# A change to a kernel

A Trainium2 kernel in Tile. Each change is traced through the code before it is run; then its result is given, and at the end why.

## The inputs

The reference program's inputs, by name, type and shape:

~~~text
x: float32 [4, 512, 288]
cond_1152: float32 [4, 288]
L0_cond_P: float32 [288, 64]
L0_cond_W: float32 [2016, 288]
L0_cond_b: float32 [2016]
L1_cond_W_qkv: float32 [288, 864]
L1_cond_b_qkv: float32 [864]
L1_cond_W_proj: float32 [288, 288]
L1_cond_b_proj: float32 [288]
L1_cond_W_fc1: float32 [288, 1152]
L1_cond_b_fc1: float32 [1152]
L1_cond_W_fc2: float32 [1152, 288]
L1_cond_b_fc2: float32 [288]
L1_cond_W_ada: float32 [288, 1728]
L1_cond_b_ada: float32 [1728]
L2_cond_w_qkv: float32 [288, 864]
L2_cond_b_qkv: float32 [864]
L2_cond_w_proj: float32 [288, 288]
L2_cond_b_proj: float32 [288]
L2_cond_qn_g: float32 [18]
L2_cond_qn_b: float32 [18]
L2_cond_kn_g: float32 [18]
L2_cond_kn_b: float32 [18]
L2_cond_w1: float32 [288, 1152]
L2_cond_b1: float32 [1152]
L2_cond_w2: float32 [1152, 288]
L2_cond_b2: float32 [288]
L2_cond_w_ada: float32 [288, 1728]
L2_cond_b_ada: float32 [1728]
L3_cond_w_adaln: float32 [288, 1728]
L3_cond_b_adaln: float32 [1728]
L3_cond_w_qkv: float32 [288, 864]
L3_cond_b_qkv: float32 [864]
L3_cond_w_proj: float32 [288, 288]
L3_cond_b_proj: float32 [288]
L3_cond_w_gate: float32 [288, 4]
L3_cond_w1: float32 [4, 288, 1152]
L3_cond_b1: float32 [4, 1152]
L3_cond_w2: float32 [4, 1152, 288]
L3_cond_b2: float32 [4, 288]
~~~

## The kernel

This version passes the check below. Parts that the changes do not touch are left out, as marked.

~~~python
import itertools
from contextlib import ExitStack
import concourse.bass as bass
import concourse.tile as tile
from concourse import mybir
from concourse._compat import with_exitstack
from concourse.masks import make_identity
F32 = mybir.dt.float32
AF = mybir.ActivationFunctionType
ALU = mybir.AluOpType
AX = mybir.AxisListType
PSUM = bass.MemoryType.PSUM
B, T, C = 4, 512, 288
NT = 4
KC, KP = 3, 96
H, HD, HS = 16, 18, 32
NG = 4
FF = 1152
NF = FF // 128
NE = 4
D = 64
NSK = D * (D - 1) // 2
SQUARINGS = 16
ORDER = 10
SCALE = HD ** -0.5
DIAG = 1e-30
@with_exitstack
def cond_seq_kernel(ctx: ExitStack, tc: tile.TileContext, a: dict, out: bass.AP):
    nc = tc.nc
    dma = nc.sync.dma_start
    ctx.enter_context(nc.allow_non_contiguous_dma(reason="small vectors and padded heads"))
    const = ctx.enter_context(tc.tile_pool(name="const", bufs=1))
    wattn = ctx.enter_context(tc.tile_pool(name="wattn", bufs=2))
    wmlp = ctx.enter_context(tc.tile_pool(name="wmlp", bufs=1))
    ps = ctx.enter_context(tc.tile_pool(name="ps", bufs=2, space=PSUM))
    def pmm(name):
        return ps.tile([128, 512], F32, tag="mm", name=name)
    def pbig(name):
        return ps.tile([128, 2, 512], F32, tag="big", name=name)
    def pacc(name):
        return ps.tile([128, 512], F32, tag="acc", name=name)
    def row(v):
        return v.rearrange("(o n) -> o n", o=1)
    P_in = const.tile([KP, KC, D], F32, name="P_in")
    dma(P_in, a["L0_cond_P"].rearrange("(k p) d -> p k d", p=KP))
    cond = const.tile([B, C], F32, name="cond")
    nc.scalar.dma_start(cond, a["cond_1152"])
    x = []
    for b in range(B):
        xb = const.tile([128, NT, C], F32, name=f"x{b}")
        nc.scalar.dma_start(xb, a["x"][b].rearrange("(p j) c -> p j c", j=NT))
        x.append(xb)
    ident = const.tile([128, 128], F32, name="ident")
    make_identity(nc, ident)
    ones = const.tile([1, 128], F32, name="ones")
    nc.gpsimd.memset(ones, 1.0)
    eps6 = const.tile([128, 1], F32, name="eps6")
    nc.gpsimd.memset(eps6, 1e-6)
    eps5 = const.tile([128, 1], F32, name="eps5")
    nc.gpsimd.memset(eps5, 1e-5)
    bcast = const.tile([H, NG, 128], F32, name="bcast")
# ... lines 62 to 68 left out
    sumsel = const.tile([128, NG, H], F32, name="sumsel")
# ... lines 70 to 76 left out
    ones18 = const.tile([128, 1], F32, name="ones18")
    nc.vector.tensor_reduce(ones18, sumsel[:, 0, 0:4], AX.X, ALU.add)
    def head_mask(t, width, val):
        nc.gpsimd.memset(t, val)
        for base, mult in ((0, 1), (HD - 1, -1)):
            nc.gpsimd.affine_select(
                out=t, in_=t, compare_op=ALU.is_ge, fill=0.0, base=base,
                pattern=[[-mult * HS, 4], [0, width]], channel_multiplier=mult,
            )
    varsel = const.tile([128, 4, HS], F32, name="varsel")
    head_mask(varsel, HS, 1.0 / HD)
    def feat_tile(pool, name):
        t = pool.tile([KP + 1, KC, T], F32, name=name)
        nc.gpsimd.memset(t[KP:KP + 1, KC - 1, :], 1.0)
        return t
    hT = [feat_tile(const, f"hT{i}") for i in range(2)]
    def kk(k):
        return KP + 1 if k == KC - 1 else KP
    def mm_c(o, lhs, rhs):
        for k in range(KC):
            nc.tensor.matmul(o, lhs(k, kk(k)), rhs(k, kk(k)), start=(k == 0), stop=(k == KC - 1))
    WA, WM = [], []
    def load(t, src):
        tc.keep_in_program_order(dma(t, src))
    def load_attn(l, w_qkv, b_qkv, w_proj, b_proj):
        w_qkv, b_qkv, w_proj, b_proj = a[w_qkv], a[b_qkv], a[w_proj], a[b_proj]
        wqk = wattn.tile([KP + 1, KC, 2, H, HS], F32, tag="wqk", name=f"wqk{l}")
        nc.gpsimd.memset(wqk.rearrange("p k s h r -> p (k s h r)"), 0.0)
        nc.gpsimd.memset(wqk[KP:KP + 1, KC - 1, 1, :, HD:HD + 1], 1.0)
        wv = wattn.tile([KP + 1, KC, C], F32, tag="wv", name=f"wv{l}")
        wp = wattn.tile([128, NG, C], F32, tag="wp", name=f"wp{l}")
        nc.gpsimd.memset(wp, 0.0)
        for s in range(2):
            cols = slice(s * C, (s + 1) * C)
            for k in range(KC):
                load(wqk[0:KP, k, s, :, 0:HD],
                     w_qkv[k * KP:(k + 1) * KP, cols].rearrange("p (h d) -> p h d", d=HD))
            load(wqk[KP:KP + 1, KC - 1, s, :, 0:HD], row(b_qkv[cols]).rearrange("o (h d) -> o h d", d=HD))
        load(wv[0:KP], w_qkv[:, 2 * C:3 * C].rearrange("(k p) n -> p k n", p=KP))
        load(wv[KP:KP + 1, KC - 1, :], row(b_qkv[2 * C:3 * C]))
        w4 = w_proj.rearrange("(g h d) n -> h d g n", g=NG, d=HD)
        for h in range(4):
            load(wp[h * HS:h * HS + HD], w4[h])
        load(wp[HD:HD + 1, 0, :], row(b_proj))
        return wqk, wv, wp
    def load_mlp(l, w1, b1, w2, b2=None, pool=None):
        w1, b1, w2 = (a[v] if isinstance(v, str) else v for v in (w1, b1, w2))
        pool = pool or wmlp
        t1 = pool.tile([KP + 1, KC, FF], F32, tag="w1", name=f"w1_{l}")
        load(t1[0:KP], w1.rearrange("(k p) n -> p k n", p=KP))
        load(t1[KP:KP + 1, KC - 1, :], row(b1))
        t2 = pool.tile([128, NF, C], F32, tag="w2", name=f"w2_{l}")
# ... lines 129 to 131 left out
        t3 = pool.tile([1, C], F32, tag="b2", name=f"b2_{l}")
        load(t3, row(a[b2]))
        return t1, t2, t3
    sc = const.tile([B, C], F32, name="sc")
    nc.scalar.activation(sc, cond, AF.Silu)
    scT = const.tile([KP + 1, KC, B], F32, name="scT")
    nc.gpsimd.memset(scT[KP:KP + 1, KC - 1, :], 1.0)
    pt = pmm("p_sc")
    for k in range(KC):
        nc.tensor.transpose(pt[:KP, k * B:(k + 1) * B], sc[:, k * KP:(k + 1) * KP], ident[:B, :B])
    nc.vector.tensor_copy(scT[0:KP].rearrange("p k b -> p (k b)"), pt[:KP, :KC * B])
    modT = []
    grow = const.tile([6 * B, C], F32, name="grow")
    def to_featT(dst, b, src, scale=None, bias=None):
        for k in range(KC):
            p = pmm(f"p_t{b}_{k}")
            for j in range(NT):
                nc.tensor.transpose(p[:KP, j * 128:(j + 1) * 128], src[j][:, k * KP:(k + 1) * KP], ident)
            if scale is None:
                nc.scalar.copy(dst[0:KP, k, :], p[:KP, :])
            else:
                nc.scalar.activation(dst[0:KP, k, :], p[:KP, :], AF.Identity,
                                     bias=bias[:, k, b:b + 1], scale=scale[:, k, b:b + 1])
            yield
    with tc.tile_pool(name="l0", bufs=1) as l0, tc.tile_pool(name="l0w", bufs=2) as l0w, \
            tc.tile_pool(name="scratch", bufs=1, space=bass.MemoryType.DRAM) as scratch:
        X = l0.tile([D, 2 * D], F32, name="X")
        At = l0.tile([D, C], F32, name="At")
        Wt = l0.tile([D, D], F32, name="Wt")
        pt = pmm("p_G")
        for k in range(KC):
            nc.tensor.matmul(pt[:D, :D], P_in[:, k, :], P_in[:, k, :], start=(k == 0), stop=(k == KC - 1))
        nc.vector.scalar_tensor_tensor(X[:, :D], ident[:D, :D], DIAG, pt[:D, :D], ALU.mult, ALU.add)
        nc.vector.tensor_copy(X[:, D:], ident[:D, :D])
        pt = pmm("p_At")
        for k in range(KC):
            nc.tensor.transpose(pt[:D, k * KP:(k + 1) * KP], P_in[:, k, :], ident[:KP, :KP])
        nc.vector.tensor_copy(Wt, pt[:D, :D])
        nc.scalar.copy(At, pt[:D, :C])
        minus = l0.tile([D, D], F32, name="minus")
        nc.gpsimd.memset(minus, -1.0)
        nc.gpsimd.affine_select(out=minus, in_=minus, compare_op=ALU.is_gt, fill=0.0, base=0,
                                pattern=[[-1, D]], channel_multiplier=1)
        U = l0.tile([KP, KC, D], F32, name="U")
        QT = l0.tile([D, C], F32, name="QT")
        Fm = l0.tile([D, D], F32, name="Fm")
        Nm = l0.tile([D, D], F32, name="Nm")
        Rh = l0.tile([D, D], F32, name="Rh")
        Hs = l0.tile([D, D], F32, name="Hs")
        def to_all(name, i, src):
            p = pbig(name)[:D, 0, :src.shape[-1]]
            nc.tensor.matmul(p, ident[:D, i:i + 1].to_broadcast([D, D]), src, start=True, stop=True)
            return p
        dve = tc.keep_in_program_order
        def gram_step(i):
            bc = to_all(f"g_bc{i}", i, X[:, i:i + D + 1])
            rn = l0w.tile([D, 1], F32, tag="rn", name=f"rn{i}")
            dve(nc.vector.reciprocal(rn, bc[:, 0:1]))
            dve(nc.vector.scalar_tensor_tensor(Fm[:, i:i + 1], X[:, i:i + 1], rn, minus[:, i:i + 1],
                                               ALU.mult, ALU.mult))
            dve(nc.vector.scalar_tensor_tensor(X[:, i + 1:i + D + 1], bc[:, 1:], Fm[:, i:i + 1],
                                               X[:, i + 1:i + D + 1], ALU.mult, ALU.add))
            nc.scalar.activation(Nm[:, i:i + 1], bc[:, 0:1], AF.Sqrt, scale=0.25)
            nc.gpsimd.tensor_mul(Rh[:, i:i + 1], Fm[:, i:i + 1], Nm[:, i:i + 1])
        def sign_step(i):
# ... lines 197 to 201 left out
            st = l0w.tile([D, 4], F32, tag="st", name=f"st{i}")
# ... lines 203 to 208 left out
        def skew_and_exp():
            yield
            WT = l0.tile([KP + 1, KC, NSK + 1], F32, name="WT")
# ... lines 212 to 214 left out
            for g in range(4):
                wr = l0w.tile([126, 4, C], F32, tag="wr", name=f"wr{g}")
                dma(wr, wrows[g])
                for k in range(KC):
                    p = pmm(f"p_WT{g}_{k}")
                    for t in range(4):
                        nc.tensor.transpose(p[:KP, t * 126:(t + 1) * 126], wr[:, t, k * KP:(k + 1) * KP],
                                            ident[:126, :126])
                    nc.scalar.copy(WT[0:KP, k, 1 + g * 504:1 + (g + 1) * 504], p[:KP, :504])
                    yield
                    yield
            pv = pmm("p_v")
            for k in range(KC):
                for q in range(4):
                    nc.tensor.matmul(pv[q * 32:q * 32 + B, :504], scT[0:kk(k), k, :],
                                     WT[0:kk(k), k, 1 + q * 504:1 + (q + 1) * 504], start=(k == 0), stop=(k == KC - 1))
            vs = l0.tile([128, 504], F32, name="vs")
            vd = scratch.tile([B, NSK + 8], F32, name="vd")
            for q in range(4):
                r = slice(q * 32, q * 32 + B)
                nc.scalar.copy(vs[r, :], pv[r, :504])
                dma(vd[:, 1 + q * 504:1 + (q + 1) * 504], vs[r, :])
            yield
            up = l0.tile([128, 2, D], F32, name="up")
# ... lines 239 to 245 left out
            for h in range(2):
                r = slice(h * D, (h + 1) * D)
                nc.gpsimd.affine_select(out=up[r], in_=up[r], compare_op=ALU.is_gt, fill=0.0, base=0,
                                        pattern=[[0, 2], [1, D]], channel_multiplier=-1)
            for _ in range(2 * 20 - 1):
                yield
            pt = pmm("p_up")
            for n in range(2):
                for h in range(2):
                    r = slice(h * D, (h + 1) * D)
                    nc.tensor.matmul(pt[r, n * D:(n + 1) * D], up[r, n, :], ident[r, r], start=True, stop=True)
            yield
            S = l0.tile([128, 4, D], F32, name="S")
            Sf = S.rearrange("i m j -> i (m j)")
            dve(nc.vector.tensor_sub(Sf[:, :2 * D], up.rearrange("i n j -> i (n j)"), pt[:, :2 * D]))
            dve(nc.vector.tensor_scalar_mul(Sf[:, 2 * D:], Sf[:, :2 * D], -(0.5 ** SQUARINGS)))
            dve(nc.vector.tensor_scalar_mul(Sf[:, :2 * D], Sf[:, :2 * D], 0.5 ** SQUARINGS))
            yield
            def products(name, left, right):
                p = pacc(name)
                for m in range(4):
                    for h in range(2):
                        r = slice(h * D, (h + 1) * D)
                        nc.tensor.matmul(p[r, m * D:(m + 1) * D], left[r, (m + 2) % 4, :], right[r, m, :],
                                         start=True, stop=True)
                return p[:, :4 * D]
            E = S
            for n in range(ORDER, 1, -1):
                p = products(f"p_ser{n}", S, E)
                yield
                E = l0w.tile([128, 4, D], F32, tag="E", name=f"ser{n}")
# ... lines 277 to 279 left out
            for n in range(SQUARINGS):
                p = products(f"p_sq{n}", E, E)
                yield
                E2 = l0w.tile([128, 4, D], F32, tag="E", name=f"sq{n}")
                dve(nc.vector.scalar_tensor_tensor(E2.rearrange("i m j -> i (m j)"), E.rearrange("i m j -> i (m j)"),
                                                   2.0, p, ALU.mult, ALU.add))
                E = E2
                yield
            Eb = l0.tile([D, B, D], F32, name="Eb")
# ... lines 289 to 291 left out
        def modulations():
            md = l0.tile([128, C], F32, name="md")
            nc.gpsimd.memset(md, 0.0)
            was = {}
            def load(n):
                w, bias = (("L1_cond_W_ada", "L1_cond_b_ada"), ("L2_cond_w_ada", "L2_cond_b_ada"),
                           ("L3_cond_w_adaln", "L3_cond_b_adaln"))[n // 2]
                wa = was[n] = l0w.tile([KP + 1, KC, 3 * C], F32, tag="wa", name=f"wa{n}", bufs=2)
                cols = slice(n % 2 * 3 * C, (n % 2 + 1) * 3 * C)
                nc.scalar.dma_start(wa[0:KP], a[w][:, cols].rearrange("(k p) n -> p k n", p=KP))
                nc.scalar.dma_start(wa[KP:KP + 1, KC - 1, :], row(a[bias][cols]))
# ... lines 303 to 305 left out
            for n in range(6):
                l, half = divmod(n, 2)
                if half == 0:
                    mt = const.tile([KP, 4, KC, B], F32, name=f"modT{l}")
                    gr = l0w.tile([B, 2, C], F32, tag="gr", name=f"gr{l}", bufs=1)
                p = pmm(f"p_mod{n}")
                for k in range(KC):
                    for s in range(3):
                        nc.tensor.matmul(p[s * 32:s * 32 + B, :C], scT[0:kk(k), k, :],
                                         was[n][0:kk(k), k, s * C:(s + 1) * C], start=(k == 0), stop=(k == KC - 1))
                for s in range(2):
                    q = (2 * half + s) * 32
                    nc.scalar.copy(md[q:q + B], p[s * 32:s * 32 + B, :C])
                nc.scalar.copy(gr[:, half, :], p[64:64 + B, :C])
                dma(grow[(n * B):(n + 1) * B, :], gr[:, half, :])
                yield
                if n + 2 < 6:
                    load(n + 2)
                yield
                if half:
                    pt = pmm(f"p_modT{l}")
                    for k in range(KC):
                        nc.tensor.transpose(pt[:KP, k * 128:(k + 1) * 128], md[:, k * KP:(k + 1) * KP], ident)
                    nc.scalar.copy(mt, pt[:KP, :KC * 128].rearrange("p (k s r) -> p s k r", k=KC, r=32)[:, :, :, :B])
                    for s in (1, 3):
                        nc.gpsimd.tensor_scalar_add(mt[:, s], mt[:, s], 1.0)
                    modT.append(mt)
                yield
        def featT():
            for b in range(B):
                t = l0.tile([KP, KC, T], F32, name=f"xT{b}")
                xT.append(t)
                for _ in to_featT(t, b, [x[b][:, j, :] for j in range(NT)]):
                    yield
        Rm, xT = [], []
# ... lines 341 to 356 left out
        E = Rm[0]
        dg = l0.tile([D, 4], F32, name="dg")
        norm, rnorm, sign4 = (dg[:, n:n + 1] for n in range(3))
        junk = l0.tile([D, D], F32, name="junk")
        nc.vector.scalar_tensor_tensor(junk, Nm, 2.0, ident[:D, :D], ALU.mult, ALU.mult, accum_out=norm)
        nc.vector.reciprocal(rnorm, norm)
        pt = pmm("p_E")
        nc.tensor.transpose(pt[:D, :D], X[:, D:], ident[:D, :D])
        Em = l0.tile([D, D], F32, name="Em")
        nc.scalar.copy(Em, pt[:D, :D])
        pt = pmm("p_Q")
        nc.tensor.matmul(pt[:D, :C], Em, At, start=True, stop=True)
        nc.vector.tensor_scalar_mul(QT, pt[:D, :C], rnorm)
        pt = pmm("p_U")
        for k in range(KC):
            nc.tensor.transpose(pt[:KP, k * D:(k + 1) * D], QT[:, k * KP:(k + 1) * KP], ident[:D, :D])
        nc.scalar.copy(U.rearrange("p k d -> p (k d)"), pt[:KP, :KC * D])
        z = []
        for b in range(B):
            p = pmm(f"p_z{b}")
            for k in range(KC):
                nc.tensor.matmul(p[:D, :], U[:, k, :], xT[b][:, k, :], start=(k == 0), stop=(k == KC - 1))
            t = l0.tile([D, T], F32, name=f"z{b}")
            nc.scalar.copy(t, p[:D, :])
            z.append(t)
        nc.vector.scalar_tensor_tensor(junk, Hs, 4.0, ident[:D, :D], ALU.mult, ALU.mult, accum_out=sign4)
        Es = l0.tile([D, B, D], F32, name="Es")
        nc.vector.scalar_tensor_tensor(Es, E, sign4,
                                       Hs.rearrange("p (o d) -> p o d", o=1).to_broadcast([D, B, D]),
                                       ALU.mult, ALU.mult)
        for b in range(B):
            p = pmm(f"p_RU{b}")
            nc.tensor.matmul(p[:D, :C], Es[:, b, :], QT, start=True, stop=True)
            t = l0w.tile([D, C], F32, tag="RU", name=f"RU{b}")
            nc.scalar.copy(t, p[:D, :C])
            for j in range(NT):
                p = pmm(f"p_xr{b}_{j}")
                nc.tensor.matmul(p[:, :C], z[b][:, j * 128:(j + 1) * 128], t, start=True, stop=True)
                nc.vector.tensor_add(x[b][:, j, :], p[:, :C], x[b][:, j, :])
    NB, LOOK = 3 * B, 10
    work = ctx.enter_context(tc.tile_pool(name="work", bufs=2))
    def stats_of(l, part, b):
        mv = work.tile([128, NT, 2], F32, tag="mv", name=f"mv{l}_{part}_{b}")
        for j in range(NT):
            s6 = work.tile([128, 6], F32, tag="s6", name=f"s6_{l}_{part}_{b}_{j}", bufs=4)
# ... lines 402 to 405 left out
        r = work.tile([128, 2, NT], F32, tag="rstd", name=f"rstd{l}_{part}_{b}")
# ... lines 407 to 416 left out
    LN = {}
    def layernorm(l, part, b, dst):
        yield from stats_of(l, part, b)
        mv, rstd = LN.pop((l, part, b))
        xn = []
        for j in range(NT):
            t = work.tile([128, C], F32, tag="xn", name=f"xn{l}_{part}_{b}_{j}", bufs=4)
            nc.vector.tensor_scalar(t, x[b][:, j, :], mv[:, j, 0:1], rstd[:, j:j + 1], ALU.subtract, ALU.mult)
            xn.append(t)
            if j % 2:
                yield 0.4
        for _ in to_featT(dst, b, xn, modT[l][:, 2 * part + 1], modT[l][:, 2 * part]):
            yield 0.7
    def gate(l, part, b):
        p = pmm(f"p_gate{l}_{part}_{b}")
        r = (2 * l + part) * B + b
        nc.tensor.matmul(p[:, :C], ident[:6 * B, r:r + 1].to_broadcast([6 * B, 128]), grow, start=True, stop=True)
        t = work.tile([128, C], F32, tag="gate", name=f"gate{l}_{part}_{b}")
        nc.scalar.copy(t, p[:, :C])
        return t
    def add_gated(l, part, b, j, src, g):
        t = work.tile([128, C], F32, tag="gated", name=f"gated{l}_{part}_{b}_{j}", bufs=3)
        nc.vector.tensor_mul(t, src, g)
        nc.gpsimd.tensor_add(x[b][:, j, :], x[b][:, j, :], t)
    def hidden(pool, tag, bufs, l, b, h, w1, func):
        gs = []
        for f0 in range(0, NF, 2):
            fs = range(f0, min(f0 + 2, NF))
            p = pbig(f"p_h{l}_{b}_{f0}")
            for n, f in enumerate(fs):
                mm_c(p[:, n, :], lambda k, m: w1[0:m, k, f * 128:(f + 1) * 128], lambda k, m: h[0:m, k, :])
            t = pool.tile([128, 2, T], F32, tag=tag, name=f"hid{l}_{b}_{f0}", bufs=bufs)
            nc.scalar.activation(t[:, :len(fs), :], p[:, :len(fs), :], func)
            gs += [t[:, n, :] for n in range(len(fs))]
        return gs
    def mlp_out(l, b, j, gs, w2, b2):
        p = pmm(f"p_y{l}_{b}_{j}")
        for f in range(NF):
            nc.tensor.matmul(p[:, :C], gs[f][:, j * 128:(j + 1) * 128], w2[:, f, :], start=(f == 0),
                             stop=(b2 is None and f == NF - 1))
        if b2 is not None:
            nc.tensor.matmul(p[:, :C], ones, b2, start=False, stop=True)
        return p[:, :C]
    def preload():
        tc.keep_in_program_order(nc.scalar.preload_act_table_set("natural_log_exp_and_others"))
    def expert(e, pool=None):
        return load_mlp(f"e{e}", a["L3_cond_w1"][e], a["L3_cond_b1"][e], a["L3_cond_w2"][e], pool=pool)
    with tc.tile_pool(name="attn", bufs=2) as at:
        p4 = at.tile([128, 4], F32, name="p4", bufs=1)
# ... lines 466 to 471 left out
        V, M = [], []
        for i in range(2):
            t = at.tile([128, NT, H, HS], F32, name=f"V{i}", tag=f"V{i}", bufs=1)
# ... lines 475 to 477 left out
            t = at.tile([128, NT, 4, HS], F32, name=f"M{i}", tag=f"M{i}", bufs=1)
            nc.gpsimd.memset(t, 0.0)
            M.append(t)
        Q = [[None] * NG for _ in range(NB)]
        K = [[None] * NG for _ in range(NB)]
        O = [[] for _ in range(NB)]
        H2 = {}
        def center_heads(wqk):
            w = wqk.rearrange("p k s h r -> p (k s h) r")[:, :, 0:HD]
            m = work.tile([KP + 1, KC * 2 * H, 1], F32, tag="wmean", name="wmean", bufs=1)
            nc.vector.tensor_reduce(m, w, AX.X, ALU.add)
            nc.gpsimd.tensor_scalar_mul(m, m, -1.0 / HD)
            nc.gpsimd.tensor_add(w, w, m.to_broadcast([KP + 1, KC * 2 * H, HD]))
        def project(n):
            l, b = divmod(n, B)
            wqk, wv, _ = WA[l]
            h = hT[n % 2]
            yield from layernorm(l, 0, b, h)
            def qk_tile(s, g):
                p = pmm(f"p_qk{n}_{s}_{g}")
                for k in range(KC):
                    m = kk(k)
                    nc.tensor.matmul(p, wqk[0:m, k, s, 4 * g:4 * g + 4, :].rearrange("p h r -> p (h r)"),
                                     h[0:m, k, :], start=(k == 0), stop=(k == KC - 1))
                    if k < KC - 1:
                        yield 0.86
                t = at.tile([128, T], F32, tag=f"qk{s}", name=f"qk{n}_{s}_{g}", bufs=6)
                (Q, K)[s][n][g] = t
                if l != 1:
                    if s == 0:
                        nc.scalar.activation(t, p, AF.Copy, scale=SCALE)
                    else:
                        nc.vector.tensor_copy(t, p)
                    yield 0.86
                    return
                tmp = at.tile([128, 2, T], F32, tag="e", name=f"tmp{n}_{s}_{g}", bufs=6)
                sq, rs = tmp[:, 0, :], tmp[:, 1, :]
                nc.vector.tensor_copy(t, p)
                nc.scalar.activation(sq, p, AF.Square)
                yield 0.86
                p = pmm(f"p_var{n}_{s}_{g}")
                nc.tensor.matmul(p, varsel.rearrange("p h r -> p (h r)"), sq, start=True, stop=True)
                nc.scalar.activation(rs, p, AF.Ln, bias=eps5)
                nc.scalar.activation(rs, rs, AF.Exp, scale=-0.5)
                yield 0.86
                nc.vector.scalar_tensor_tensor(t, t, p4[:, 2 * s:2 * s + 1], rs, ALU.mult, ALU.mult)
                nc.gpsimd.tensor_scalar(t, t, p4[:, 2 * s + 1:2 * s + 2], None, ALU.add)
                yield 0.1
            def v_tile(j):
                p = pmm(f"p_v{n}_{j}")
                mm_c(p[:, :C], lambda k, m: h[0:m, k, j * 128:(j + 1) * 128], lambda k, m: wv[0:m, k, :])
                nc.vector.tensor_copy(V[n % 2][:, j, :, 0:HD], p[:, :C].rearrange("p (h d) -> p h d", d=HD))
                yield 1.47
            for g in range(2):
                yield from qk_tile(0, g)
                yield from qk_tile(1, g)
            for j in range(NT):
                yield from v_tile(j)
            for g in range(2, NG):
                yield from qk_tile(0, g)
                yield from qk_tile(1, g)
        def maxima(G, step):
            n, g = divmod(G, NG)
            j, hp = divmod(step, 2)
            p = pbig(f"p_s{G}_{step}")
            for i in range(2):
                r = slice((2 * hp + i) * HS, (2 * hp + i + 1) * HS)
                nc.tensor.matmul(p[:, i, :], Q[n][g][r, j * 128:(j + 1) * 128], K[n][g][r, :], start=True, stop=True)
            nc.vector.tensor_reduce(M[G % 2][:, j, 2 * hp:2 * hp + 2, HD:HD + 1], p, AX.X, ALU.max)
        def take_maxima(G):
            n, g = divmod(G, NG)
            p = pmm(f"p_m{G}")
            for j in range(NT):
                nc.tensor.transpose(p[:, j * 128:(j + 1) * 128], M[G % 2][:, j].rearrange("p h r -> p (h r)"), ident)
            nc.vector.tensor_sub(Q[n][g], Q[n][g], p)
        def weigh(G, step):
            n, g = divmod(G, NG)
            c, hp = step // 2, 1 - step % 2
            p = pbig(f"p_st{G}_{step}")
            for i in range(2):
                r = slice((2 * hp + i) * HS, (2 * hp + i + 1) * HS)
                nc.tensor.matmul(p[:, i, :], K[n][g][r, c * 128:(c + 1) * 128], Q[n][g][r, :], start=True, stop=True)
            e = at.tile([128, 2, T], F32, tag="e", name=f"e{G}_{step}", bufs=6)
            nc.scalar.activation(e, p, AF.Exp)
            return e
        def sum_values(G, po, c, es):
            n, g = divmod(G, NG)
            for h in range(4):
                nc.tensor.matmul(po[h * HS:(h + 1) * HS, :], V[n % 2][:, c, 4 * g + h, :], es[1 - h // 2][:, h % 2, :],
                                 start=(c == 0), stop=(c == NT - 1))
        def finish(n):
            l, b = divmod(n, B)
            o = O[n]
            p = pmm(f"p_sum{n}")
            for g in range(NG):
                nc.tensor.matmul(p[:H, :], sumsel[:, g, :], o[g], start=(g == 0), stop=(g == NG - 1))
                yield 0.86
            rs = at.tile([H, T], F32, tag="rs", name=f"rs{n}", bufs=1)
            for j in range(NT):
                cols = slice(j * 128, (j + 1) * 128)
                nc.vector.reciprocal(rs[:, cols], p[:H, cols])
                yield 0.5
            for g in range(NG):
                p = pmm(f"p_rsum{n}_{g}")
                nc.tensor.matmul(p, bcast[:, g, :], rs, start=True, stop=True)
                nc.vector.tensor_mul(o[g], o[g], p)
                yield 0.86
            gt = gate(l, 0, b)
            yield 0.5
            for j in range(NT):
                p = pmm(f"p_o{n}_{j}")
                for g in range(NG):
                    nc.tensor.matmul(p[:, :C], o[g][:, j * 128:(j + 1) * 128], WA[l][2][:, g, :],
                                     start=(g == 0), stop=(g == NG - 1))
                    if g == 1:
                        yield 0.98
                add_gated(l, 0, b, j, p[:, :C], gt)
                yield 0.98
        def end_of(n):
            yield from finish(n)
            l, b = divmod(n, B)
            if l < 2:
                H2[n] = hT[(n + 1) % 2]
                yield from layernorm(l, 1, b, H2[n])
        def mlp(n):
            l, b = divmod(n, B)
            w1, w2, b2 = WM[l]
            gt = gate(l, 1, b)
            gs = hidden(at, "e", 6, l, b, H2.pop(n), w1, (AF.Gelu_apprx_tanh, AF.Gelu)[l])
            preload()
            for j in range(NT):
                add_gated(l, 1, b, j, mlp_out(l, b, j, gs, w2, b2), gt)
        def pull(gen, budget):
            while budget > 0:
                cost = next(gen, None)
                if cost is None:
                    return 0.0
                budget -= cost
            return budget
        def attend(n, fill, total):
            left = 0.0
            per = total / (8 * NG)
            for g in range(NG):
                G = NG * n + g
                po = pacc(f"p_av{G}")
                es = []
                for step in range(8):
                    ahead, mstep = divmod(8 * G + step + LOOK, 8)
                    if ahead < NG * NB:
                        maxima(ahead, mstep)
                    es.append(weigh(G, step))
                    if step == 8 - 2 and G + 1 < NG * NB:
                        take_maxima(G + 1)
                    left = pull(fill, left + per)
                    if step % 2:
                        sum_values(G, po, step // 2, es[-2:])
                t = at.tile([128, T], F32, tag="o", name=f"o{G}", bufs=5)
                nc.scalar.copy(t, po)
                O[n].append(t)
            pull(fill, 1e9)
        preload()
        first = project(0)
        pull(first, 16.5)
        for t in range(LOOK):
# ... lines 642 to 645 left out
        pull(first, 1e9)
        for n in range(NB):
            parts = [end_of(n - 1)] if n else []
            total = 29.0 if n else 0.0
            if n + 1 < NB:
                parts.append(project(n + 1))
                total += 44.0 if (n + 1) // B == 1 else 33.0
            if n == 1 or n == B + 1:
                l = n // B + 1
                WA.append(load_attn(l, *(("L2_cond_w_qkv", "L2_cond_b_qkv", "L2_cond_w_proj", "L2_cond_b_proj"),
                                         ("L3_cond_w_qkv", "L3_cond_b_qkv", "L3_cond_w_proj", "L3_cond_b_proj"))[l - 1]))
                if l == 1:
                    center_heads(WA[1][0])
            attend(n, itertools.chain(*parts), total)
            if 1 <= n <= 2 * B:
                mlp(n - 1)
            if n == B:
                WM.append(load_mlp(1, "L2_cond_w1", "L2_cond_b1", "L2_cond_w2", "L2_cond_b2"))
            if n == 2 * B:
                WM.append(expert(0))
        pull(end_of(NB - 1), 1e9)
    l, n16 = 2, B * NT
    with tc.tile_pool(name="moe", bufs=1) as pool, tc.tile_pool(name="moe2", bufs=2) as pool2:
        wg = pool.tile([KP, KC, NE], F32, name="wg")
        load(wg, a["L3_cond_w_gate"].rearrange("(k p) e -> p k e", p=KP))
        b2e = pool.tile([NE, C], F32, name="b2e")
        load(b2e, a["L3_cond_b2"])
        hT += [feat_tile(pool, f"hT{i}") for i in range(2, B)]
        for b in range(B):
            for _ in layernorm(l, 1, b, hT[b]):
                pass
        p = pacc("p_logit")
        for b in range(B):
            for j in range(NT):
                n = b * NT + j
                for k in range(KC):
                    nc.tensor.matmul(p[:, n * NE:(n + 1) * NE], hT[b][0:KP, k, j * 128:(j + 1) * 128],
                                     wg[:, k, :], start=(k == 0), stop=(k == KC - 1))
        lg = pool.tile([128, n16, NE], F32, name="lg")
        nc.vector.tensor_copy(lg.rearrange("p n e -> p (n e)"), p[:, :n16 * NE])
        mx = pool.tile([128, n16, 1], F32, name="mx")
        nc.vector.tensor_reduce(mx, lg, AX.X, ALU.max)
        ex = pool.tile([128, n16, NE], F32, name="ex")
        nc.vector.tensor_sub(ex, lg, mx.to_broadcast([128, n16, NE]))
        nc.scalar.activation(ex, ex, AF.Exp)
        rank = pool.tile([128, n16, NE], F32, name="rank")
        for e in range(NE):
            nc.gpsimd.memset(rank[:, :, e:e + 1], float(NE - 1 - e))
        cmp = pool.tile([128, n16, 1], F32, name="cmp")
# ... lines 695 to 699 left out
        cw = pool.tile([128, n16, NE], F32, name="cw")
        nc.vector.scalar_tensor_tensor(cw.rearrange("p n e -> p (n e)"), rank.rearrange("p n e -> p (n e)"),
                                       1.5, ex.rearrange("p n e -> p (n e)"), ALU.is_lt, ALU.mult)
        tot = pool.tile([128, n16, 1], F32, name="tot")
        nc.vector.tensor_reduce(tot, cw, AX.X, ALU.add)
        nc.vector.reciprocal(tot, tot)
        nc.vector.tensor_mul(cw, cw, tot.to_broadcast([128, n16, NE]))
        acc = []
        for b in range(B):
            p = pmm(f"p_cw{b}")
            for j in range(NT):
                nc.tensor.transpose(p[:NE, j * 128:(j + 1) * 128], cw[:, b * NT + j, :], ident)
            cwT = pool2.tile([NE, T], F32, tag="cwT", name=f"cwT{b}")
            nc.scalar.copy(cwT, p[:NE, :])
            t = pool.tile([128, NT, C], F32, name=f"acc{b}")
            for j in range(NT):
                p = pmm(f"p_b2{b}_{j}")
                nc.tensor.matmul(p[:, :C], cwT[:, j * 128:(j + 1) * 128], b2e, start=True, stop=True)
                nc.scalar.copy(t[:, j, :], p[:, :C])
            acc.append(t)
        weights = WM[-1]
        for e in range(NE):
            t1, t2, _ = weights
            if e + 1 < NE:
                weights = expert(e + 1, wmlp if e % 2 else pool)
            for b in range(B):
                gt = gate(l, 1, b) if e == NE - 1 else None
# ... lines 727 to 735 left out
_INS = ['x', 'cond_1152', 'L0_cond_P', 'L0_cond_W', 'L0_cond_b',
# ... lines 737 to 743 left out
_OUTS = [((4, 512, 288), 'float32')]
def kernel(**inputs):
# ... lines 746 to 751 left out
    arrays, args = {}, {}
    for name in _INS:
        v = _np.ascontiguousarray(inputs[name])
        arrays[f"in_{name}_dram"] = v
        args[name] = nc.dram_tensor(f"in_{name}_dram", v.shape, _mybir.dt.from_np(v.dtype), kind="ExternalInput").ap()
    outs = []
    for i, (shape, dtype) in enumerate(_OUTS):
        dt = _mybir.dt.from_np(_np.dtype(dtype))
        outs.append(nc.dram_tensor(f"out_{i}_dram", shape, dt, kind="ExternalOutput").ap())
# ... lines 761 to 765 left out
~~~

## The check

Each version is built for the chip and then run in the instruction-level simulator with its race detector on. The run must end, and the outputs must be finite and agree with the reference within bounds. A version can fail by a data race, a semaphore race, a deadlock, NaN or inf, wrong values, a read of memory that it has not written, or a refusal by the build. The simulator fills memory that was never written with NaN and refuses most reads of bytes that still belong to an earlier tile. Tile gives a tile its slot at its first write; tiles of one tag take their slots in the order in which the code first writes them, while other ready work may be reordered; a deadlock over slots is found when the kernel is built.

## Change 1, to the kernel above

~~~diff
--- before.py
+++ after.py
@@ -27,6 +27,13 @@
 @with_exitstack
 def cond_seq_kernel(ctx: ExitStack, tc: tile.TileContext, a: dict, out: bass.AP):
     nc = tc.nc
+    pinned = [False]
+    def pe(ins):
+        return tc.keep_in_program_order(ins) if pinned[0] else ins
+    def matmul(*args, **kw):
+        return pe(nc.tensor.matmul(*args, **kw))
+    def transpose(*args):
+        return pe(nc.tensor.transpose(*args))
     dma = nc.sync.dma_start
     ctx.enter_context(nc.allow_non_contiguous_dma(reason="small vectors and padded heads"))
     const = ctx.enter_context(tc.tile_pool(name="const", bufs=1))
@@ -94,7 +101,7 @@
         return KP + 1 if k == KC - 1 else KP
     def mm_c(o, lhs, rhs):
         for k in range(KC):
-            nc.tensor.matmul(o, lhs(k, kk(k)), rhs(k, kk(k)), start=(k == 0), stop=(k == KC - 1))
+            matmul(o, lhs(k, kk(k)), rhs(k, kk(k)), start=(k == 0), stop=(k == KC - 1))
     WA, WM = [], []
     def load(t, src):
         tc.keep_in_program_order(dma(t, src))
@@ -138,7 +145,7 @@
     nc.gpsimd.memset(scT[KP:KP + 1, KC - 1, :], 1.0)
     pt = pmm("p_sc")
     for k in range(KC):
-        nc.tensor.transpose(pt[:KP, k * B:(k + 1) * B], sc[:, k * KP:(k + 1) * KP], ident[:B, :B])
+        transpose(pt[:KP, k * B:(k + 1) * B], sc[:, k * KP:(k + 1) * KP], ident[:B, :B])
     nc.vector.tensor_copy(scT[0:KP].rearrange("p k b -> p (k b)"), pt[:KP, :KC * B])
     modT = []
     grow = const.tile([6 * B, C], F32, name="grow")
@@ -146,7 +153,7 @@
         for k in range(KC):
             p = pmm(f"p_t{b}_{k}")
             for j in range(NT):
-                nc.tensor.transpose(p[:KP, j * 128:(j + 1) * 128], src[j][:, k * KP:(k + 1) * KP], ident)
+                transpose(p[:KP, j * 128:(j + 1) * 128], src[j][:, k * KP:(k + 1) * KP], ident)
             if scale is None:
                 nc.scalar.copy(dst[0:KP, k, :], p[:KP, :])
             else:
@@ -160,12 +167,12 @@
         Wt = l0.tile([D, D], F32, name="Wt")
         pt = pmm("p_G")
         for k in range(KC):
-            nc.tensor.matmul(pt[:D, :D], P_in[:, k, :], P_in[:, k, :], start=(k == 0), stop=(k == KC - 1))
+            matmul(pt[:D, :D], P_in[:, k, :], P_in[:, k, :], start=(k == 0), stop=(k == KC - 1))
         nc.vector.scalar_tensor_tensor(X[:, :D], ident[:D, :D], DIAG, pt[:D, :D], ALU.mult, ALU.add)
         nc.vector.tensor_copy(X[:, D:], ident[:D, :D])
         pt = pmm("p_At")
         for k in range(KC):
-            nc.tensor.transpose(pt[:D, k * KP:(k + 1) * KP], P_in[:, k, :], ident[:KP, :KP])
+            transpose(pt[:D, k * KP:(k + 1) * KP], P_in[:, k, :], ident[:KP, :KP])
         nc.vector.tensor_copy(Wt, pt[:D, :D])
         nc.scalar.copy(At, pt[:D, :C])
         minus = l0.tile([D, D], F32, name="minus")
@@ -180,7 +187,7 @@
         Hs = l0.tile([D, D], F32, name="Hs")
         def to_all(name, i, src):
             p = pbig(name)[:D, 0, :src.shape[-1]]
-            nc.tensor.matmul(p, ident[:D, i:i + 1].to_broadcast([D, D]), src, start=True, stop=True)
+            matmul(p, ident[:D, i:i + 1].to_broadcast([D, D]), src, start=True, stop=True)
             return p
         dve = tc.keep_in_program_order
         def gram_step(i):
@@ -218,7 +225,7 @@
                 for k in range(KC):
                     p = pmm(f"p_WT{g}_{k}")
                     for t in range(4):
-                        nc.tensor.transpose(p[:KP, t * 126:(t + 1) * 126], wr[:, t, k * KP:(k + 1) * KP],
+                        transpose(p[:KP, t * 126:(t + 1) * 126], wr[:, t, k * KP:(k + 1) * KP],
                                             ident[:126, :126])
                     nc.scalar.copy(WT[0:KP, k, 1 + g * 504:1 + (g + 1) * 504], p[:KP, :504])
                     yield
@@ -226,7 +233,7 @@
             pv = pmm("p_v")
             for k in range(KC):
                 for q in range(4):
-                    nc.tensor.matmul(pv[q * 32:q * 32 + B, :504], scT[0:kk(k), k, :],
+                    matmul(pv[q * 32:q * 32 + B, :504], scT[0:kk(k), k, :],
                                      WT[0:kk(k), k, 1 + q * 504:1 + (q + 1) * 504], start=(k == 0), stop=(k == KC - 1))
             vs = l0.tile([128, 504], F32, name="vs")
             vd = scratch.tile([B, NSK + 8], F32, name="vd")
@@ -253,7 +260,7 @@
             for n in range(2):
                 for h in range(2):
                     r = slice(h * D, (h + 1) * D)
-                    nc.tensor.matmul(pt[r, n * D:(n + 1) * D], up[r, n, :], ident[r, r], start=True, stop=True)
+                    matmul(pt[r, n * D:(n + 1) * D], up[r, n, :], ident[r, r], start=True, stop=True)
             yield
             S = l0.tile([128, 4, D], F32, name="S")
             Sf = S.rearrange("i m j -> i (m j)")
@@ -266,7 +273,7 @@
                 for m in range(4):
                     for h in range(2):
                         r = slice(h * D, (h + 1) * D)
-                        nc.tensor.matmul(p[r, m * D:(m + 1) * D], left[r, (m + 2) % 4, :], right[r, m, :],
+                        matmul(p[r, m * D:(m + 1) * D], left[r, (m + 2) % 4, :], right[r, m, :],
                                          start=True, stop=True)
                 return p[:, :4 * D]
             E = S
@@ -311,7 +318,7 @@
                 p = pmm(f"p_mod{n}")
                 for k in range(KC):
                     for s in range(3):
-                        nc.tensor.matmul(p[s * 32:s * 32 + B, :C], scT[0:kk(k), k, :],
+                        matmul(p[s * 32:s * 32 + B, :C], scT[0:kk(k), k, :],
                                          was[n][0:kk(k), k, s * C:(s + 1) * C], start=(k == 0), stop=(k == KC - 1))
                 for s in range(2):
                     q = (2 * half + s) * 32
@@ -325,7 +332,7 @@
                 if half:
                     pt = pmm(f"p_modT{l}")
                     for k in range(KC):
-                        nc.tensor.transpose(pt[:KP, k * 128:(k + 1) * 128], md[:, k * KP:(k + 1) * KP], ident)
+                        transpose(pt[:KP, k * 128:(k + 1) * 128], md[:, k * KP:(k + 1) * KP], ident)
                     nc.scalar.copy(mt, pt[:KP, :KC * 128].rearrange("p (k s r) -> p s k r", k=KC, r=32)[:, :, :, :B])
                     for s in (1, 3):
                         nc.gpsimd.tensor_scalar_add(mt[:, s], mt[:, s], 1.0)
@@ -361,21 +368,21 @@
         nc.vector.scalar_tensor_tensor(junk, Nm, 2.0, ident[:D, :D], ALU.mult, ALU.mult, accum_out=norm)
         nc.vector.reciprocal(rnorm, norm)
         pt = pmm("p_E")
-        nc.tensor.transpose(pt[:D, :D], X[:, D:], ident[:D, :D])
+        transpose(pt[:D, :D], X[:, D:], ident[:D, :D])
         Em = l0.tile([D, D], F32, name="Em")
         nc.scalar.copy(Em, pt[:D, :D])
         pt = pmm("p_Q")
-        nc.tensor.matmul(pt[:D, :C], Em, At, start=True, stop=True)
+        matmul(pt[:D, :C], Em, At, start=True, stop=True)
         nc.vector.tensor_scalar_mul(QT, pt[:D, :C], rnorm)
         pt = pmm("p_U")
         for k in range(KC):
-            nc.tensor.transpose(pt[:KP, k * D:(k + 1) * D], QT[:, k * KP:(k + 1) * KP], ident[:D, :D])
+            transpose(pt[:KP, k * D:(k + 1) * D], QT[:, k * KP:(k + 1) * KP], ident[:D, :D])
         nc.scalar.copy(U.rearrange("p k d -> p (k d)"), pt[:KP, :KC * D])
         z = []
         for b in range(B):
             p = pmm(f"p_z{b}")
             for k in range(KC):
-                nc.tensor.matmul(p[:D, :], U[:, k, :], xT[b][:, k, :], start=(k == 0), stop=(k == KC - 1))
+                matmul(p[:D, :], U[:, k, :], xT[b][:, k, :], start=(k == 0), stop=(k == KC - 1))
             t = l0.tile([D, T], F32, name=f"z{b}")
             nc.scalar.copy(t, p[:D, :])
             z.append(t)
@@ -386,12 +393,12 @@
                                        ALU.mult, ALU.mult)
         for b in range(B):
             p = pmm(f"p_RU{b}")
-            nc.tensor.matmul(p[:D, :C], Es[:, b, :], QT, start=True, stop=True)
+            matmul(p[:D, :C], Es[:, b, :], QT, start=True, stop=True)
             t = l0w.tile([D, C], F32, tag="RU", name=f"RU{b}")
             nc.scalar.copy(t, p[:D, :C])
             for j in range(NT):
                 p = pmm(f"p_xr{b}_{j}")
-                nc.tensor.matmul(p[:, :C], z[b][:, j * 128:(j + 1) * 128], t, start=True, stop=True)
+                matmul(p[:, :C], z[b][:, j * 128:(j + 1) * 128], t, start=True, stop=True)
                 nc.vector.tensor_add(x[b][:, j, :], p[:, :C], x[b][:, j, :])
     NB, LOOK = 3 * B, 10
     work = ctx.enter_context(tc.tile_pool(name="work", bufs=2))
@@ -430,7 +437,7 @@
     def gate(l, part, b):
         p = pmm(f"p_gate{l}_{part}_{b}")
         r = (2 * l + part) * B + b
-        nc.tensor.matmul(p[:, :C], ident[:6 * B, r:r + 1].to_broadcast([6 * B, 128]), grow, start=True, stop=True)
+        matmul(p[:, :C], ident[:6 * B, r:r + 1].to_broadcast([6 * B, 128]), grow, start=True, stop=True)
         t = work.tile([128, C], F32, tag="gate", name=f"gate{l}_{part}_{b}")
         nc.scalar.copy(t, p[:, :C])
         return t
@@ -452,10 +459,10 @@
     def mlp_out(l, b, j, gs, w2, b2):
         p = pmm(f"p_y{l}_{b}_{j}")
         for f in range(NF):
-            nc.tensor.matmul(p[:, :C], gs[f][:, j * 128:(j + 1) * 128], w2[:, f, :], start=(f == 0),
+            matmul(p[:, :C], gs[f][:, j * 128:(j + 1) * 128], w2[:, f, :], start=(f == 0),
                              stop=(b2 is None and f == NF - 1))
         if b2 is not None:
-            nc.tensor.matmul(p[:, :C], ones, b2, start=False, stop=True)
+            matmul(p[:, :C], ones, b2, start=False, stop=True)
         return p[:, :C]
     def preload():
         tc.keep_in_program_order(nc.scalar.preload_act_table_set("natural_log_exp_and_others"))
@@ -497,7 +504,7 @@
                 p = pmm(f"p_qk{n}_{s}_{g}")
                 for k in range(KC):
                     m = kk(k)
-                    nc.tensor.matmul(p, wqk[0:m, k, s, 4 * g:4 * g + 4, :].rearrange("p h r -> p (h r)"),
+                    matmul(p, wqk[0:m, k, s, 4 * g:4 * g + 4, :].rearrange("p h r -> p (h r)"),
                                      h[0:m, k, :], start=(k == 0), stop=(k == KC - 1))
                     if k < KC - 1:
                         yield 0.86
@@ -516,7 +523,7 @@
                 nc.scalar.activation(sq, p, AF.Square)
                 yield 0.86
                 p = pmm(f"p_var{n}_{s}_{g}")
-                nc.tensor.matmul(p, varsel.rearrange("p h r -> p (h r)"), sq, start=True, stop=True)
+                matmul(p, varsel.rearrange("p h r -> p (h r)"), sq, start=True, stop=True)
                 nc.scalar.activation(rs, p, AF.Ln, bias=eps5)
                 nc.scalar.activation(rs, rs, AF.Exp, scale=-0.5)
                 yield 0.86
@@ -542,13 +549,13 @@
             p = pbig(f"p_s{G}_{step}")
             for i in range(2):
                 r = slice((2 * hp + i) * HS, (2 * hp + i + 1) * HS)
-                nc.tensor.matmul(p[:, i, :], Q[n][g][r, j * 128:(j + 1) * 128], K[n][g][r, :], start=True, stop=True)
+                matmul(p[:, i, :], Q[n][g][r, j * 128:(j + 1) * 128], K[n][g][r, :], start=True, stop=True)
             nc.vector.tensor_reduce(M[G % 2][:, j, 2 * hp:2 * hp + 2, HD:HD + 1], p, AX.X, ALU.max)
         def take_maxima(G):
             n, g = divmod(G, NG)
             p = pmm(f"p_m{G}")
             for j in range(NT):
-                nc.tensor.transpose(p[:, j * 128:(j + 1) * 128], M[G % 2][:, j].rearrange("p h r -> p (h r)"), ident)
+                transpose(p[:, j * 128:(j + 1) * 128], M[G % 2][:, j].rearrange("p h r -> p (h r)"), ident)
             nc.vector.tensor_sub(Q[n][g], Q[n][g], p)
         def weigh(G, step):
             n, g = divmod(G, NG)
@@ -556,21 +563,21 @@
             p = pbig(f"p_st{G}_{step}")
             for i in range(2):
                 r = slice((2 * hp + i) * HS, (2 * hp + i + 1) * HS)
-                nc.tensor.matmul(p[:, i, :], K[n][g][r, c * 128:(c + 1) * 128], Q[n][g][r, :], start=True, stop=True)
+                matmul(p[:, i, :], K[n][g][r, c * 128:(c + 1) * 128], Q[n][g][r, :], start=True, stop=True)
             e = at.tile([128, 2, T], F32, tag="e", name=f"e{G}_{step}", bufs=6)
             nc.scalar.activation(e, p, AF.Exp)
             return e
         def sum_values(G, po, c, es):
             n, g = divmod(G, NG)
             for h in range(4):
-                nc.tensor.matmul(po[h * HS:(h + 1) * HS, :], V[n % 2][:, c, 4 * g + h, :], es[1 - h // 2][:, h % 2, :],
+                matmul(po[h * HS:(h + 1) * HS, :], V[n % 2][:, c, 4 * g + h, :], es[1 - h // 2][:, h % 2, :],
                                  start=(c == 0), stop=(c == NT - 1))
         def finish(n):
             l, b = divmod(n, B)
             o = O[n]
             p = pmm(f"p_sum{n}")
             for g in range(NG):
-                nc.tensor.matmul(p[:H, :], sumsel[:, g, :], o[g], start=(g == 0), stop=(g == NG - 1))
+                matmul(p[:H, :], sumsel[:, g, :], o[g], start=(g == 0), stop=(g == NG - 1))
                 yield 0.86
             rs = at.tile([H, T], F32, tag="rs", name=f"rs{n}", bufs=1)
             for j in range(NT):
@@ -579,7 +586,7 @@
                 yield 0.5
             for g in range(NG):
                 p = pmm(f"p_rsum{n}_{g}")
-                nc.tensor.matmul(p, bcast[:, g, :], rs, start=True, stop=True)
+                matmul(p, bcast[:, g, :], rs, start=True, stop=True)
                 nc.vector.tensor_mul(o[g], o[g], p)
                 yield 0.86
             gt = gate(l, 0, b)
@@ -587,7 +594,7 @@
             for j in range(NT):
                 p = pmm(f"p_o{n}_{j}")
                 for g in range(NG):
-                    nc.tensor.matmul(p[:, :C], o[g][:, j * 128:(j + 1) * 128], WA[l][2][:, g, :],
+                    matmul(p[:, :C], o[g][:, j * 128:(j + 1) * 128], WA[l][2][:, g, :],
                                      start=(g == 0), stop=(g == NG - 1))
                     if g == 1:
                         yield 0.98
@@ -616,7 +623,7 @@
             return budget
         def attend(n, fill, total):
             left = 0.0
-            per = total / (8 * NG)
+            per = max(total / (8 * NG), 1.6)
             for g in range(NG):
                 G = NG * n + g
                 po = pacc(f"p_av{G}")
@@ -635,6 +642,7 @@
                 nc.scalar.copy(t, po)
                 O[n].append(t)
             pull(fill, 1e9)
+        pinned[0] = True
         preload()
         first = project(0)
         pull(first, 16.5)
@@ -646,10 +654,10 @@
         pull(first, 1e9)
         for n in range(NB):
             parts = [end_of(n - 1)] if n else []
-            total = 29.0 if n else 0.0
+            total = (22.2 if n < 2 * B + 1 else 17.5) if n else 0.0
             if n + 1 < NB:
                 parts.append(project(n + 1))
-                total += 44.0 if (n + 1) // B == 1 else 33.0
+                total += 39.2 if (n + 1) // B == 1 else 31.5
             if n == 1 or n == B + 1:
                 l = n // B + 1
                 WA.append(load_attn(l, *(("L2_cond_w_qkv", "L2_cond_b_qkv", "L2_cond_w_proj", "L2_cond_b_proj"),
@@ -664,6 +672,7 @@
             if n == 2 * B:
                 WM.append(expert(0))
         pull(end_of(NB - 1), 1e9)
+        pinned[0] = False
     l, n16 = 2, B * NT
     with tc.tile_pool(name="moe", bufs=1) as pool, tc.tile_pool(name="moe2", bufs=2) as pool2:
         wg = pool.tile([KP, KC, NE], F32, name="wg")
@@ -679,7 +688,7 @@
             for j in range(NT):
                 n = b * NT + j
                 for k in range(KC):
-                    nc.tensor.matmul(p[:, n * NE:(n + 1) * NE], hT[b][0:KP, k, j * 128:(j + 1) * 128],
+                    matmul(p[:, n * NE:(n + 1) * NE], hT[b][0:KP, k, j * 128:(j + 1) * 128],
                                      wg[:, k, :], start=(k == 0), stop=(k == KC - 1))
         lg = pool.tile([128, n16, NE], F32, name="lg")
         nc.vector.tensor_copy(lg.rearrange("p n e -> p (n e)"), p[:, :n16 * NE])
@@ -708,13 +717,13 @@
         for b in range(B):
             p = pmm(f"p_cw{b}")
             for j in range(NT):
-                nc.tensor.transpose(p[:NE, j * 128:(j + 1) * 128], cw[:, b * NT + j, :], ident)
+                transpose(p[:NE, j * 128:(j + 1) * 128], cw[:, b * NT + j, :], ident)
             cwT = pool2.tile([NE, T], F32, tag="cwT", name=f"cwT{b}")
             nc.scalar.copy(cwT, p[:NE, :])
             t = pool.tile([128, NT, C], F32, name=f"acc{b}")
             for j in range(NT):
                 p = pmm(f"p_b2{b}_{j}")
-                nc.tensor.matmul(p[:, :C], cwT[:, j * 128:(j + 1) * 128], b2e, start=True, stop=True)
+                matmul(p[:, :C], cwT[:, j * 128:(j + 1) * 128], b2e, start=True, stop=True)
                 nc.scalar.copy(t[:, j, :], p[:, :C])
             acc.append(t)
         weights = WM[-1]
~~~

### Trace

1. Hunks in order.
 - New `pinned`, `pe`, `matmul`, `transpose`: wrappers around `nc.tensor.*`, which register the instruction for program order while `pinned[0]` is true.
 - `mm_c`, `p_sc`, `to_featT`, all layer-0 sites, `modulations`, `p_E` to `p_xr`: call sites renamed, with PSUM tags mm, big and acc and operands unchanged.
 - `gate`, `mlp_out`, `qk_tile`, `p_var`, `maxima`, `take_maxima`, `weigh`, `sum_values`, `finish`: renamed.
 - `attend`: `per = max(total / (8 * NG), 1.6)`.
 - `pinned[0] = True` before `preload()`, and False after `pull(end_of(NB - 1), 1e9)`.
 - `total`: 29 becomes 22.2 or 17.5; 44/33 becomes 39.2/31.5.
 - MoE sites: renamed, unpinned.

2. Names and arguments. `transpose(*args)` takes positional arguments only, and every printed call is positional. `matmul` passes `start` and `stop` through `**kw`. Both names are bound at the top of the kernel, and no printed local rebinds them. The calls reach the same engine with the same operands, so legality and flags are unaltered. `keep_in_program_order` already wraps single instructions in `load` and `dve`.

3. What the pin adds. TensorE instructions of the attention phase are now scheduled as written. If program order is feasible for every tag, each slot wait points to earlier instructions and no cycle arises. If a tile's first write precedes, in the text, the last read of the tile whose slot it needs, the pinned matmuls could close a cycle. Each tag therefore needs a count.

4. Costs of the fill. `finish`: 4×0.86 + 4×0.5 + 4×0.86 + 0.5 + 4×1.96 = 17.22. `layernorm` prints 0.8 + 2.1 = 2.9, plus `stats_of`, whose yields are partly left out; the total 31.5 suggests about 2.1. A qk tile for l != 1 costs 2.58 and for l == 1 3.54; V costs 5.88. With that 2.1, project comes to 5 + 20.64 + 5.88 = 31.5, or 39.2 for l == 1, so the two new constants agree with each other. `17.5` applies from n = 9, where `end_of(8)` has no layernorm because of `if l < 2`; n = 8 still gets 22.2 for `end_of(7)`, l = 1.

5. Tag o, bufs=5. O[n-1] holds four and O[n][0] takes the fifth, after pull 8. O[n][1] is written after 16 pulls and needs O[n-1][0] free. Is its last read already in the text? That read is the `p_o` matmul with j=3, g=0, at cost 9.38 + 3×1.96 = 15.26.
 - n=1: per = 53.7/32 = 1.678, 16 pulls = 26.8, past it.
 - n=3 to 6: 61.4/32 = 1.919, 30.7.
 - n=9, 10: 49/32 = 1.53, raised to 1.6, 25.6.
 - n=11: 17.5/32 = 0.547 would give only 8.75, before the read. The floor gives 25.6.
 Closed by `max(total / (8 * NG), 1.6)`.

6. Tags qk0 and qk1, bufs=6. Q[n+1][2] needs Q[n][0], last read in `weigh(4n, 7)` at local step 7; Q[n+1][3] needs Q[n][1], last read at step 15. The earliest fill is n=0, raised to 1.6. Q[1][2] is written at about 21.2 + 1.72 = 22.9, step 14. Q[1][3] is written at about 28.1, step 17; K[1][3] is later. Even if `stats_of` cost nothing, the Q tiles would be written at 20.8 and 26.0, steps 13 and 16, and the pull at step 16 follows `weigh(1,7)` at step 15. For n >= 1 the fill puts `finish` first, so g=2 begins no earlier than about cost 38 (step 24 in the n=9 case). Order is feasible.

7. Does the slower fill leave a `None` in `Q[n][g]` when `maxima` looks ten steps on? Heads of n+1, g=0, are needed before the pull at step 22, after 22 pulls.
 - n=1: 36.9 against 22.2+5+5.16 = 32.4.
 - n=3: 42.2 against 22.2+5+7.08 = 34.3.
 - n=9: 35.2 against 27.4.
 - n=0: 35.2 against 10.2.
 g=1 is needed after 30 pulls: 50.3 against 37.5 for n=1, and 57.6 against 41.4 for n=3. All exist. Prologue lines 642 to 645 are left out, but `pull(first, 16.5)` before them is unchanged and covers about 15.3.

8. Tag mm, bufs=2, one bank each. The chain runs one filler at a time, and it can hold one mm tile across a yield (`p_qk`, `p_sum`, `p_o`). `take_maxima` takes the other and ends with `tensor_sub` before returning. In the l == 1 path, `p_qk` is read by the copy and `Square` before `p_var` is taken. `to_featT`, `p_rsum` and `gate` read their tile before yielding. Peak is two.

9. Tag big, bufs=2: `maxima`, `weigh` and `hidden` each write and then read before the next allocation. Tag acc, bufs=2: one `po` per G, copied at the group's end.

10. Tag e, bufs=6. In `attend` two e tiles are live until `sum_values`; one `tmp` for l == 1 lives over roughly two pulls. `hidden` makes 5 tiles (f0 = 0, 2, 4, 6, 8), after the attend tiles were all read, and `mlp_out` reads them before the next attend. Peak is 5.

11. Fixed buffers. For n = 2 to 9, `project(n+1)` writes `hT[(n+1)%2]`, last read by `mlp(n-2)`, called at the end of iteration n-1. `end_of(n-1)` writes `hT[n%2]`, read by `project(n)`, exhausted by `pull(fill, 1e9)`. `V[(n+1)%2]` was last read by attend(n-1). M[G%2] is overwritten for G+2 at step 6 of G, after `take_maxima(G)` in the previous group. Data order holds.

12. Weights. wattn, bufs=2: WA[2] is loaded at n=5; WA[0]'s last read is `finish(3)` in attend(4). wmlp, bufs=1: the n=4 load follows `mlp(3)`, the n=8 load follows `mlp(7)`. Pinned loads and pinned matmuls agree in order. rs, bufs=1, and xn, bufs=4, serve one generator at a time.

13. PSUM conflicts: `weigh` and `maxima` place their two row tiles in separate banks of `big`; `sum_values` uses column tiles over full K. The Trainium skill's PSUM page says different quadrants of one bank may be accessed together and that different row tiles are not able to access the same bank at the same time; neither grouping changed. Accumulations interleaved by yields sit in different tiles, hence different banks.

14. Weighing: arithmetic is unchanged, no space is added, and every counted tag is feasible in written order. The riskiest place is O[n][1] in the five `o` slots, in the n=11 pass under a pinned TensorE; the 1.6 floor closes it. The remaining doubt lies in the left-out prologue and `stats_of` lines. The forecast is that the version builds and agrees with the reference.

Verdict before the run: it passes the check (chance of passing: 88 in 100).

### Result

The version passed the check. It also gave the right result on a Trainium2 chip.

## Why change 1 passed

A near version deadlocked:

~~~text
DeadlockException: Deadlock detected!
Tile xn2_1_1_0_10394 (needed by I-10395, InstTensorScalarPtr from kernel.py::431) is waiting for a slot of tag 'xn' of pool 'work' (bufs=4); all of that tag's slots are held by xn2_1_0_0_10348, xn2_1_0_1_10350, xn2_1_0_2_10352, xn2_1_0_3_10354.
Tile o45_10069 (needed by I-10070, InstTensorCopy from kernel.py::642) is waiting for a slot of tag 'o' of pool 'attn' (bufs=5); all of that tag's slots are held by o40_9427, o41_9599, o42_9732, o43_9853, o44_9958.
Tile p_av47_10180 (needed by I-10194, InstMatmult from kernel.py::34) is waiting for a slot of tag 'acc' of pool 'ps' (bufs=2); all of that tag's slots are held by p_av45_9960, p_av46_10071.
[cut]
~~~

From that version to this one:

~~~diff
--- before.py
+++ after.py
@@ -624,5 +624,5 @@
         def attend(n, fill, total):
             left = 0.0
-            per = total / (8 * NG)
+            per = max(total / (8 * NG), 1.6)
             for g in range(NG):
                 G = NG * n + g
~~~

Without the floor, the tightest place is tag `o` (`bufs=5`) in the last pass, n = 11, where only `end_of(10)` fills. `o45` needs the slot of `o40`, whose last read is the pinned `p_o` matmul with j = 3, g = 0, at fill cost 9.38 + 3×1.96 = 15.26.

In the near version `per` is 17.5/32 = 0.547. The first write of `p_av47` follows pull 26, at 14.2, while that read is issued at pull 28, at 15.3. The pinned TensorE order therefore puts `p_av47` first. The message and the code give the rest of the ring: `p_av47` waits for an `acc` slot held by `p_av45` and `p_av46`; `p_av45` is freed by its copy into `o45`; `o45` waits because `o40` to `o44` hold every slot; `o40` waits for the matmul behind `p_av47`. The `xn` wait is likely downstream.

`max(total / (8 * NG), 1.6)` gives 25.6 after 16 pulls, so the read of `o40` stands in the text before `nc.scalar.copy(t, po)` writes `o45`. The deciding rule, that a slot's releasing read must not be pinned behind a matmul that needs that slot's new tile, comes from the code and the message. The kernel before the change left TensorE unpinned, so the scheduler was free to issue that matmul earlier; its `total` of 29.0 also put that matmul at pull 17, ahead of `p_av47` in the text.

The trace in hindsight. Step 5 decided it: it counted the `o` slots, put the last read at 15.26 against 8.75 without the floor and 25.6 with it, and named the line that closes it. It did not follow the ring through tag `acc`, which step 9 covers only as "copied at the group's end"; the near version's message supplies that link. The cost 17.22 recounts as written; 31.5, 39.2 and the margins of steps 6 and 7 recount with 2.1 taken for `stats_of`. Steps 4, 6 and 7 rest partly on the left-out `stats_of` yields, inferred as 2.1 from the total; the prologue loop was also left out. The pass settles both doubts for this version.

To carry over. When a change pins one engine to program order, recount every slot-limited tag pass by pass, including the last pass with its smaller fill. Check that the last read freeing a slot is not issued behind a pinned instruction that depends on the slot's next tile.
